# A change to a kernel

A Trainium2 kernel in raw Bass for eight cores. Each change is traced through the code before it is run; then its result is given, and at the end why.

## The inputs

From the reference program:

~~~python
kernel_name = 'mk_adaln_d1_jaxref_1024_5a232f'
~~~

The reference program's inputs, by name, type and shape, before any split over the cores:

~~~text
L0_attn_x: float32 [8, 4096, 1024]
L0_attn_norm1_w: float32 [1024]
L0_attn_norm1_b: float32 [1024]
L0_attn_wq: float32 [1024, 1024]
L0_attn_bq: float32 [1024]
L0_attn_wk: float32 [1024, 1024]
L0_attn_bk: float32 [1024]
L0_attn_wv: float32 [1024, 1024]
L0_attn_bv: float32 [1024]
L0_attn_wg: float32 [1024, 1024]
L0_attn_bg: float32 [1024]
L0_attn_wo: float32 [1024, 1024]
L0_attn_bo: float32 [1024]
L0_attn_gn_w: float32 [1024]
L0_attn_gn_b: float32 [1024]
L0_attn_norm2_w: float32 [1024]
L0_attn_norm2_b: float32 [1024]
L0_attn_w_in: float32 [1024, 5460]
L0_attn_b_in: float32 [5460]
L0_attn_w_out: float32 [2730, 1024]
L0_attn_b_out: float32 [1024]
L0_ffn_gamma1: float32 [1024]
L0_ffn_Wq: float32 [1024, 1024]
L0_ffn_bq: float32 [1024]
L0_ffn_Wdown: float32 [1024, 64]
L0_ffn_bdown: float32 [64]
L0_ffn_Wup: float32 [64, 2048]
L0_ffn_bup: float32 [2048]
L0_ffn_Wo: float32 [1024, 1024]
L0_ffn_bo: float32 [1024]
L0_ffn_gamma2: float32 [1024]
L0_ffn_Wg: float32 [1024, 8]
L0_ffn_bg: float32 [8]
L0_ffn_We: float32 [8, 1024, 1024]
L0_c: float32 [8, 1024]
L0_wmod: float32 [1024, 6144]
~~~

## The kernel

This version passes the check below. Parts that the changes do not touch are left out, as marked.

~~~python
import contextlib
import numpy as np
import concourse.bass as bass
import concourse.mybir as mybir
from concourse.bass_utils import run_bass_kernel_spmd
F32 = mybir.dt.float32
BF16 = mybir.dt.bfloat16
AF = mybir.ActivationFunctionType
ALU = mybir.AluOpType
AXL = mybir.AxisListType
D = 1024
NCH = 8
H = 16
HD = 64
T = 4096
TT = 256
NT = T // TT
CB = 128
NHID = 2730
NPD = 2816
NPC = 22
EPS1 = 1e-5
EPSR = 1e-6
INVD = 1.0 / D
def _gamma():
    return 1.0 - 2.0 ** (-5.0 - np.arange(H, dtype=np.float64))
def host_consts():
    gam = _gamma()
    n = np.arange(CB, dtype=np.float64)
    DT = np.zeros((128, H * 128), np.float32)
# ... lines 31 to 34 left out
    GCOLW = np.zeros((128, 1024), np.float32)
# ... lines 36 to 38 left out
    GROW = np.zeros((128, 8 * 128), np.float32)
# ... lines 40 to 42 left out
    GBLK = np.zeros((128, 8), np.float32)
# ... lines 44 to 49 left out
def fmv(v):
    return np.ascontiguousarray(np.asarray(v, np.float32).reshape(-1, 128).T)
# ... lines 52 to 66 left out
    def __init__(self, sems):
        self.sems, self.count = sems, {}
    def on(self, engine):
        self.engine = engine
        return self
    def go(self, ins, name):
        ins.then_inc(self.sems[name], 1)
        self.count[name] = self.count.get(name, 0) + 1
        self.name = name
    def settle(self):
        self.engine.wait_ge(self.sems[self.name], self.count[self.name])
    def __call__(self, ins, name):
        self.go(ins, name)
        self.settle()
def build(nc):
    def din(name, shape, dt=F32):
        return nc.dram_tensor(name, list(shape), dt, kind="ExternalInput").ap()
# ... lines 84 to 95 left out
    FMV = {"w1": NCH, "b1": NCH, "w2": NCH, "b2": NCH, "bq": NCH, "bk": NCH, "bg": NCH, "gnw": NCH,
# ... lines 97 to 101 left out
    ROWS = ("bv", "bo", "b_out")
    row_h = {k: din("row_" + k, [1, D]) for k in ROWS}
    CN = host_consts()
    cons_h = {k: din(k, v.shape) for k, v in CN.items()}
    out_h = nc.dram_tensor("out", [T, D], F32, kind="ExternalOutput").ap()
    def dsc(name, shape, dt=F32):
        return nc.dram_tensor(name, list(shape), dt, kind="Internal").ap()
    xb_s = dsc("xb_s", [T, D])
    x1_s = dsc("x1_s", [T, D])
    xf_s = dsc("xf_s", [T, D])
    MODS = ("sa", "A", "ga", "sb", "B", "gb")
    mod_s = dsc("mod_s", [6, 128, D])
    class Semaphores(dict):
        part = "s"
        def __missing__(self, name):
            self[name] = nc.alloc_semaphore(name=self.part + "_" + name)
            return self[name]
    S = Semaphores()
    dve_turn, act_turn, pool_turn = InTurn(S), InTurn(S), InTurn(S)
    def next_part(name):
        nc.clear_and_free_semaphores(list(S.values()))
        nc.all_engine_barrier()
        S.clear()
        S.part = name
        for turn in (dve_turn, act_turn, pool_turn):
            turn.count.clear()
    big = contextlib.ExitStack()
    def sb(name, shape, dt, stack):
        return stack.enter_context(nc.sbuf_tensor(name, list(shape), dt))
    NSUB = T // 128
    identb = sb("identb", [128, 128], BF16, big)
# ... lines 133 to 140 left out
    pb = [big.enter_context(nc.psum_tensor(f"pb{i}", [128, 512], F32)) for i in range(8)]
    fm = lambda k: fmt[k]
# ... lines 143 to 146 left out
    GCOLW = sb("sb_GCOLW", [128, D], BF16, wst)
    GBLK = sb("GBLK", [128, 8], F32, wst)
# ... lines 149 to 160 left out
    def strip_load(e, s, lo, hi, name):
        if s >= 3:
            e.wait_ge(S["mod_mm"], s - 2)
        e.dma_start(
            out=wstrips[s % 3][:].rearrange("p (c n) -> p c n", n=512)[:, lo:hi, :],
            in_=wmod_h[:, 512 * s:512 * (s + 1)].rearrange("(c p) n -> p c n", p=128)[:, lo:hi, :],
        ).then_inc(S[name + str(s % 3)], 16)
    def s_sync(e):
# ... lines 169 to 175 left out
        for k in FMV:
            e.dma_start(out=fm(k)[:], in_=fmv_h[k]).then_inc(S["small"], 16)
        e.dma_start(out=fbdown[:], in_=fbdown_h).then_inc(S["small"], 16)
        e.dma_start(out=GBLK[:], in_=cons_h["GBLKc"]).then_inc(S["small"], 16)
# ... lines 180 to 185 left out
        e.wait_ge(S["modst"], 16 * 4)
        e.wait_ge(S["small"], 16 * (2 + len(FMV)))
    def s_pool(e):
        for k in ("wq", "wk", "wv", "wg", "wo"):
            e.dma_start(out=wsb[k][:].rearrange("p (c n) -> p c n", n=D),
                        in_=W_h[k].rearrange("(c p) n -> p c n", p=128)).then_inc(S["w_ld"], 16)
        for dst, src in ((DTc, cons_h["DTc"]), (GROWc, cons_h["GROWc"]), (GCOLW, cons_h["GCOLWc"]),
                         (identb, cons_h["identc"])):
            e.dma_start(out=dst[:], in_=src).then_inc(S["w_ld"], 16)
        e.wait_ge(S["w_ld"], 16 * 9)
    def s_act(e):
        do = act_turn.on(e)
        e.wait_ge(S["cvec"], 16)
        do(e.activation(out=siluc[:], in_=c_sb[:], func=AF.Silu), "siluc")
# ... lines 200 to 209 left out
    def s_dve(e):
        do = dve_turn.on(e)
        e.wait_ge(S["siluc"], 1)
        do(e.tensor_copy(out=crep[:].rearrange("p (k m) -> p k m", m=128),
                         in_=siluc[:].unsqueeze(2).broadcast_to([128, 8, 128])), "crep")
# ... lines 215 to 220 left out
        for k, f in (("bv", browf), ("bo", browf), ("b_out", browf2)):
# ... lines 222 to 225 left out
            do(e.tensor_tensor(out=t[lo, :], in0=f[lo, :], in1=brhi[lo, :], op=ALU.subtract), "va")
        e.wait_ge(S["small"], 16 * (2 + len(FMV)))
        do(e.tensor_scalar_mul(out=fm("bq")[:], in0=fm("bq")[:], scalar1=0.125), "va")
        do(e.tensor_scalar_mul(out=fm("f_bq")[:], in0=fm("f_bq")[:], scalar1=0.125), "va")
# ... lines 230 to 238 left out
    def s_pe(e):
        e.wait_ge(S["crep"], 1)
        for s in range(12):
            e.wait_ge(S["stripS" + str(s % 3)], 16 * (s // 3 + 1))
            e.wait_ge(S["stripA" + str(s % 3)], 16 * (s // 3 + 1))
            if s >= 4:
                e.wait_ge(S["modE"], s - 3)
            for k in range(NCH):
                mm = e.matmul(pb[s % 4][:], crep[:, 128 * k:128 * (k + 1)],
                              wstrips[s % 3][:, 512 * k:512 * (k + 1)],
                              start=(k == 0), stop=(k == NCH - 1))
            mm.then_inc(S["mod_mm"], 1)
# ... lines 251 to 260 left out
    NH = 8
    hs = [sb("r_hs%d" % i, [128, D], F32, p1s) for i in range(NH)]
    hrs = [sb("r_hrs%d" % i, [128, D], BF16, p1s) for i in range(4)]
# ... lines 264 to 270 left out
    G = sb("r_G", [128, 512], F32, p1s)
# ... lines 272 to 281 left out
    SLOTS = range(-7, NSUB + 3)
# ... lines 283 to 287 left out
        tau, k = tiled(s)
# ... lines 289 to 298 left out
    def p1_sync(e):
# ... lines 300 to 311 left out
        for i in range(NH):
            e.wait_ge(S["xbst%d" % i], 16 * (NSUB // NH))
    def p1_pe(e):
        ring = []
        def ring_bank(freed):
            g = len(ring)
            if g >= 2:
                e.wait_ge(S[ring[g - 2][0]], ring[g - 2][1])
            ring.append(freed)
            return pb[2 + g % 2]
        def scores(s, half):
            q, k = tv(qf[s // 2 % 2]), tv(kf[s // 2 % 2])
            t0 = 128 * (s % 2)
            e.wait_ge(S["pE"], 28 * (s // 2) + 16)
            if 4 * s + 2 * half:
                e.wait_ge(S["sp"], 4 * s + 2 * half)
            for jj in range(4):
                j = 4 * half + jj
                for hh in range(2):
                    mm = e.matmul(pb[hh][:, 128 * jj:128 * (jj + 1)],
                                  k[64 * hh:64 * (hh + 1), j, t0:t0 + 128],
                                  q[64 * hh:64 * (hh + 1), j, t0:t0 + 128],
                                  start=True, stop=True, tile_position=(64 * hh, 0))
                    if jj == 3:
                        mm.then_inc(S["St"], 1)
# ... lines 337 to 352 left out
        def project_fm(tau, key, base):
            xv = tv(xnT[tau % 2])
            e.wait_ge(S["xTE"], 8 * (tau + 1))
            for j in range(NCH):
                bank = ring_bank(("pE", 28 * tau + base + j + 1))
                for kc in range(NCH):
                    mm = e.matmul(bank[:, 0:TT], wv_[key][:, kc, 128 * j:128 * (j + 1)], xv[:, kc, :],
                                  start=(kc == 0), stop=(kc == NCH - 1))
                mm.then_inc(S["pj"], 1)
        def project_v(tau):
            xv = tv(xnT[tau % 2])
            for i in range(4):
                b, hf = i // 2, i % 2
                bank = ring_bank(("pE", 28 * tau + 16 + i + 1))
                for kc in range(NCH):
                    e.matmul(bank[:, 0:512], xv[:, kc, 128 * b:128 * (b + 1)],
                             wv_["wv"][:, kc, 512 * hf:512 * (hf + 1)], start=(kc == 0), stop=False)
                e.matmul(bank[:, 0:512], sel_rows("bv"), bias_rows("bv", hf),
                         start=False, stop=True).then_inc(S["pj"], 1)
        def key_transposes(s):
            tau, k = tiled(s)
            if tile_ok(tau) and k == 0:
                e.wait_ge(S["xTE"], 8 * tau + 4)
            if s:
                e.wait_ge(S["G"], s)
            for j in range(NCH):
                tr = e.transpose(pb[4][:].bitcast(BF16)[:, 128 * j:128 * (j + 1)],
                                 tv(kf[s // 2 % 2])[:, j, 128 * (s % 2):128 * (s % 2 + 1)], identb[:])
            tr.then_inc(S["kT"], 1)
        def output(n):
            w = wf[:].rearrange("p (c t) -> p c t", t=128)
            e.wait_ge(S["gt"], n + 1)
            for hf in range(2):
                bank = ring_bank(("xb", 2 * n + hf + 1))
                for c in range(NCH):
                    e.matmul(bank[:, 0:512], w[:, c, :], wv_["wo"][:, c, 512 * hf:512 * (hf + 1)],
                             start=(c == 0), stop=False)
                e.matmul(bank[:, 0:512], sel_rows("bo"), bias_rows("bo", hf),
                         start=False, stop=True).then_inc(S["wo"], 1)
        def gate_transposes(n):
            e.wait_ge(S["gn"], 16 * (n + 1))
            if n:
                e.wait_ge(S["gTE"], 8 * n)
            e.wait_ge(S["xTE"], 8 * min((n + 1) // 2 + 2, NT))
            for c in range(NCH):
                tr = e.transpose(pb[5][:].bitcast(BF16)[:, 128 * c:128 * (c + 1)],
                                 gnb[:, 128 * c:128 * (c + 1)], identb[:])
            tr.then_inc(S["gT"], 1)
# ... lines 401 to 449 left out
        do = act_turn.on(e)
        pe_group = {}
        def evict(out, n, func, **kw):
            g = pe_group["n"] = pe_group.get("n", 0) + 1
            e.wait_ge(S["pj"], g)
            bank = pb[2 + ring_of[g - 1] % 2]
            do.go(e.activation(out=out, in_=bank[:, 0:n], func=func, **kw), "pE")
        def normalise(n, h):
            do.go(e.activation(out=gnb[:, 64 * h:64 * (h + 1)],
                               in_=pb[6 + h // 8][:, 64 * (h % 8):64 * (h % 8 + 1)], func=AF.Identity,
                               scale=gst[:, 64 + h:65 + h], bias=gst[:, 80 + h:81 + h]), "gn")
# ... lines 461 to 560 left out
        do = dve_turn.on(e)
        do(e.memset(G[:], 0.0), "va")
        do(e.memset(Gbd[:], 0.0), "zero")
        def masked(s, half):
            for hh in range(2):
                o = 128 * (8 * hh + 4 * half)
                e.wait_ge(S["St"], 4 * s + 2 * half + 2)
                do.go(e.tensor_tensor(out=spt[:, o:o + 512], in0=pb[hh][:], in1=DTc[:, o:o + 512],
                                      op=ALU.mult), "sp")
# ... lines 570 to 689 left out
    def p2_sync(e):
        def load_norm(n):
            if n >= 4:
                e.wait_ge(S["nrm"], n - 3)
            e.dma_start(out=xb2[n % 4][:], in_=xb_s[128 * n:128 * (n + 1), :],
                        ).then_inc(S["xb%d" % (n % 4)], 16)
        def half(dram, h):
            return dram[128 * (h // 2):128 * (h // 2 + 1), 512 * (h % 2):512 * (h % 2 + 1)]
        def load_residual(h):
            if h >= 2:
                e.wait_ge(S["x1"], h - 1)
            e.dma_start(out=xr2[h % 2][:], in_=half(x_h, h)).then_inc(S["xr%d" % (h % 2)], 16)
            if h >= 3:
                e.wait_ge(S["x1st%d" % (h % 3)], 16 * (h // 3))
            e.dma_start(out=xo2[h % 3][:], in_=half(xb_s, h)).then_inc(S["xo%d" % (h % 3)], 16)
# ... lines 705 to 718 left out
        for i in range(3):
            e.wait_ge(S["x1st%d" % i], 16 * len(range(i, 2 * NSUB, 3)))
    def p2_pool(e):
        for i in range(11):
            e.dma_start(out=winv[:, :, 512 * i:512 * (i + 1)],
                        in_=winp_h[:, 512 * i:512 * (i + 1)].rearrange("(c p) n -> p c n", p=128),
                        ).then_inc(S["winp%d" % i], 16)
        e.dma_start(out=woutv, in_=woutp_h.rearrange("(c p) n -> p c n", p=128)).then_inc(S["wout"], 16)
        e.wait_ge(S["wout"], 16)
    def p2_pe(e):
        def norm_transposes(t, fills):
            for f in fills:
                if f == 0:
                    e.wait_ge(S["nrm"], 4 * (t + 1))
                if 4 * t + f >= 2:
                    e.wait_ge(S["xTE"], 2 * (4 * t + f - 1))
                for c in range(2):
                    for i in range(4):
                        tr = e.transpose(
                            pb[4 + f % 2][:].bitcast(BF16)[:, 512 * c + 128 * i:512 * c + 128 * (i + 1)],
                            nr2[i][:, 128 * (2 * f + c):128 * (2 * f + c + 1)], identb[:])
                tr.then_inc(S["xT"], 1)
        def output(t, i):
            n = 4 * t + i
            if i == 0:
                e.wait_ge(S["sv"], NPC * (t + 1))
            if n == 0:
                e.wait_ge(S["wout"], 16)
            for hf in range(2):
                bank = pb[6 + hf]
                if n:
                    e.wait_ge(S["ps"], 2 * (n - 1) + hf + 1)
                for j in range(NPC):
                    e.matmul(bank[:, 0:512], sv3[:, j, 128 * i:128 * (i + 1)],
                             woutv[:, j, 512 * hf:512 * (hf + 1)], start=(j == 0), stop=False)
                e.matmul(bank[:, 0:512], sel_rows("b_out"), bias_rows("b_out", hf),
                         start=False, stop=True).then_inc(S["wo"], 1)
# ... lines 756 to 777 left out
    def p2_act(e):
        do = act_turn.on(e)
        def rstd(t):
            e.wait_ge(S["bn"], 4 * (t + 1))
            if t:
                e.wait_ge(S["nrm"], 4 * t)
            do(e.activation(out=ln2[:], in_=mv2[:].rearrange("p (i k) -> p i k", k=2)[:, :, 1],
                            func=AF.Ln, bias=np.float32(EPS1)), "aa")
            do.go(e.activation(out=rs2[:], in_=ln2[:], func=AF.Exp, scale=np.float32(-0.5)), "rs")
        def norm_out(t):
            if t:
                e.wait_ge(S["uv"], 2 * NPC * t)
            for f in range(4):
                e.wait_ge(S["xT"], 4 * t + f + 1)
                for c in range(2):
                    ch = 2 * f + c
                    do.go(e.activation(out=xt2v[:, ch, :],
                                       in_=pb[4 + f % 2][:].bitcast(BF16)[:, 512 * c:512 * (c + 1)],
                                       func=AF.Identity, scale=fm("w2")[:, ch:ch + 1],
                                       bias=fm("b2")[:, ch:ch + 1]), "xTE")
        rstd(0)
        norm_out(0)
        for t in range(NT2):
            for j in range(NPC):
# ... lines 802 to 805 left out
                do.go(e.activation(out=su2[m % 2][:], in_=pb[2 * (j % 2)][:, 0:TT2], func=AF.Silu,
                                   bias=fm("cuv")[:, 2 * j:2 * j + 1]), "su")
                if j == 11 and t + 1 < NT2:
                    rstd(t + 1)
            if t + 1 < NT2:
                norm_out(t + 1)
    def p2_dve(e):
        do = dve_turn.on(e)
        def stats(n):
            i = n % 4
            e.wait_ge(S["xb%d" % i], 16 * (n // 4 + 1))
            if n >= 4:
                e.wait_ge(S["rs"], n // 4)
            for hf in range(2):
                do(e.bn_stats(out=bst2[:, 6 * hf:6 * (hf + 1)],
                              in_=xb2[i][:, 512 * hf:512 * (hf + 1)]), "va")
            do(e.bn_aggr(out=mv2[:, 2 * i:2 * i + 2], in_=bst2[:]), "bn")
        def normalise(n):
            i = n % 4
            e.wait_ge(S["rs"], n // 4 + 1)
            if n >= 4:
                e.wait_ge(S["xT"], 4 * (n // 4))
            do.go(e.tensor_scalar(out=nr2[i][:], in0=xb2[i][:], scalar1=mv2[:, 2 * i:2 * i + 1],
                                  scalar2=rs2[:, i:i + 1], op0=ALU.subtract, op1=ALU.mult), "nrm")
# ... lines 830 to 833 left out
        for t in range(NT2):
            if t:
                e.wait_ge(S["wo"], 8 * t)
            for j in range(NPC):
# ... lines 838 to 840 left out
                do.go(e.scalar_tensor_tensor(out=sv3[:, j, :], in0=pb[2 * (j % 2) + 1][:, 0:TT2],
                                             scalar=fm("cuv")[:, 2 * j + 1:2 * j + 2],
                                             in1=su2[m % 2][:], op0=ALU.add, op1=ALU.mult), "sv")
                if t + 1 < NT2 and j in (2, 4, 6, 8):
                    stats(4 * (t + 1) + j // 2 - 1)
                if t + 1 < NT2 and j in (14, 16, 18, 20):
                    normalise(4 * (t + 1) + j // 2 - 7)
            for h in range(8 * t, 8 * t + 8):
# ... lines 849 to 852 left out
                e.wait_ge(S["wo"], h + 1)
                do(e.tensor_tensor(out=o, in0=pb[6 + h % 2][:, 0:512], in1=o, op=ALU.add), "ps")
                do(e.tensor_tensor(out=o, in0=o, in1=garep[:, cols], op=ALU.mult), "va")
                e.wait_ge(S["xr%d" % (h % 2)], 16 * (h // 2 + 1))
                do.go(e.tensor_tensor(out=o, in0=o, in1=xr2[h % 2][:], op=ALU.add), "x1")
    with nc.Block() as blk:
        blk.sync(p2_sync)
# ... lines 860 to 867 left out
    p3s = contextlib.ExitStack()
# ... lines 869 to 871 left out
    fWo_sb = sb("fWo_sb", [128, NCH * D], BF16, p3s)
    Brep = sb("Brep", [128, D], F32, p3s)
    sbrep = sb("sbrep", [128, D], F32, p3s)
    borep = sb("borep", [128, D], F32, p3s)
    qmask = sb("qmask", [128, 64], F32, p3s)
    x1b = [sb("x1b%d" % i, [128, D], F32, p3s) for i in range(3)]
    hbs = [sb("hb%d" % i, [128, D], F32, p3s) for i in range(7)]
    hrs = [sb("hr%d" % i, [128, D], BF16, p3s) for i in range(4)]
    hnT = [sb("hnT%d" % i, [128, NCH * TT], BF16, p3s) for i in range(2)]
    Qs = [sb("Qs%d" % i, [128, NCH * TT], BF16, p3s) for i in range(2)]
    Kc = [sb("Kc%d" % i, [128, 2 * NCH * TT], BF16, p3s) for i in range(2)]
    Vf = sb("Vf", [128, NCH * TT], BF16, p3s)
    VT = [sb("VT%d" % i, [128, NCH * TT], BF16, p3s) for i in range(2)]
    z_bf = sb("z_bf", [HD, TT], BF16, p3s)
    Sm = sb("Sm", [128, D], F32, p3s)
    Pm = sb("Pm", [128, D], BF16, p3s)
    PT = [sb("PT%d" % i, [128, D], BF16, p3s) for i in range(2)]
    Of = [sb("Of%d" % i, [128, D], BF16, p3s) for i in range(2)]
    sq_junk = sb("sq_junk", [128, D], BF16, p3s)
    bst = sb("bst", [128, 12], F32, p3s)
    mv = sb("mv", [128, 4 * 2], F32, p3s)
# ... lines 893 to 896 left out
    smx = sb("smx", [128, 48], F32, p3s)
    wqv = fWq_sb[:].rearrange("p (c n) -> p c n", n=D)
    wdv = fWd_sb[:].rearrange("p (c n) -> p c n", n=HD)
    wov = fWo_sb[:].rearrange("p (c n) -> p c n", n=D)
    Smv = Sm[:].rearrange("p (g c) -> p g c", c=64)
    Pmv = Pm[:].rearrange("p (g c) -> p g c", c=64)
    SLOTS = range(-6, NSUB + 1)
    tiled = lambda s: (s // 2 + 1, s % 2)
    def p3_sync(e):
        e.dma_start(out=borep[:], in_=fborep_h).then_inc(S["k3"], 16)
        e.dma_start(out=qmask[:], in_=cons_h["qmaskc"]).then_inc(S["k3"], 16)
        e.dma_start(out=Brep[:], in_=mod_s[4]).then_inc(S["k3"], 16)
        e.dma_start(out=sbrep[:], in_=mod_s[3]).then_inc(S["k3"], 16)
        for s in SLOTS:
            n = s + 6
            if n < NSUB:
                if n >= 3:
                    e.wait_ge(S["h3"], n - 2)
                e.dma_start(out=x1b[n % 3][:], in_=x1_s[128 * n:128 * (n + 1), :],
                            ).then_inc(S["x13_%d" % (n % 3)], 16)
            if s >= 1:
                n = s - 1
                e.wait_ge(S["xf3"], 2 * n + 2)
                e.dma_start(out=xf_s[128 * n:128 * (n + 1), :], in_=hbs[n % 7][:],
                            ).then_inc(S["xf3st%d" % (n % 7)], 16)
        for i in range(7):
            e.wait_ge(S["xf3st%d" % i], 16 * len(range(i, NSUB, 7)))
    def p3_pe(e):
        def head_transposes(tau):
            for b in range(2):
                if tau:
                    e.wait_ge(S["vTE3"], 2 * tau)
                for c in range(4):
                    for k in range(2):
                        s = 2 * tau + k
                        if b + c == 0:
                            e.wait_ge(S["hr3"], s + 1)
                        tr = e.transpose(
                            pb[4 + 3 * b][:].bitcast(BF16)[:, 256 * c + 128 * k:256 * c + 128 * (k + 1)],
                            hrs[s % 4][:, 128 * (4 * b + c):128 * (4 * b + c + 1)], identb[:])
                tr.then_inc(S["hT3"], 1)
        def project(tau, k):
            hv = hnT[tau % 2][:].rearrange("p (c t) -> p c t", t=TT)
            n = 33 * tau + 17 * k
            if k == 0:
                e.wait_ge(S["hTE3"], 8 * (tau + 1))
                if n:
                    e.wait_ge(S["pE3"], n - 1)
                for kc in range(NCH):
                    mm = e.matmul(pb[2 + n % 2][0:HD, 0:TT], wdv[:, kc, :], hv[:, kc, :],
                                  start=(kc == 0), stop=(kc == NCH - 1))
                mm.then_inc(S["pj3"], 1)
                n += 1
            for j in range(4 * k, 4 * k + 4):
                if n >= 2:
                    e.wait_ge(S["pE3"], n - 1)
                for kc in range(NCH):
                    mm = e.matmul(pb[2 + n % 2][:, 0:TT], wqv[:, kc, 128 * j:128 * (j + 1)],
                                  hv[:, kc, :], start=(kc == 0), stop=(kc == NCH - 1))
                mm.then_inc(S["pj3"], 1)
                n += 1
                for kind in range(3):
                    e.wait_ge(S["pE3"], max(n - 1, 33 * tau + 1))
                    e.matmul(pb[2 + n % 2][:, 0:TT],
                             fWu_sb[:, D * kind + 128 * j:D * kind + 128 * (j + 1)], z_bf[:],
                             start=True, stop=True).then_inc(S["pj3"], 1)
                    n += 1
        def value_transposes(tau):
            e.wait_ge(S["pE3"], 33 * (tau + 1))
            e.wait_ge(S["hTE3"], 8 * (tau + 1))
            if tau:
                e.wait_ge(S["OE3"], 8 * tau)
            for b in range(2):
                for g in range(8):
                    tr = e.transpose(pb[4 + 3 * b][:].bitcast(BF16)[:, 128 * g:128 * (g + 1)],
                                     Vf[:, 128 * (8 * b + g):128 * (8 * b + g + 1)], identb[:])
                tr.then_inc(S["vT3"], 1)
        def scores(s):
            q, kk = Qs[s // 2 % 2], Kc[s // 2 % 2]
            e.wait_ge(S["pE3"], 33 * (s // 2 + 1))
            if s:
                e.wait_ge(S["Sm3"], 2 * s)
            for g in range(8):
                for q4 in range(4):
                    quad = 32 * (s % 2) + 4 * g + q4
                    for par in range(2):
                        mm = e.matmul(
                            pb[par][32 * q4:32 * (q4 + 1), 64 * g:64 * (g + 1)],
                            q[64 * par:64 * (par + 1), 32 * quad:32 * (quad + 1)],
                            kk[64 * par:64 * (par + 1), 64 * quad:64 * (quad + 1)],
                            start=True, stop=True, tile_position=(64 * par, 32 * q4))
                        if g == 7 and q4 == 3:
                            mm.then_inc(S["S3"], 1)
        def values(s):
            v, p = VT[s // 2 % 2], PT[s % 2]
            e.wait_ge(S["vTE3"], 2 * (s // 2 + 1))
            e.wait_ge(S["PT3"], s + 1)
            e.wait_ge(S["hTE3"], 8 * min(s // 2 + 2, NT))
            if s:
                e.wait_ge(S["xf3"], 2 * s)
            for g in range(8):
                vo = 128 * (8 * (s % 2) + g)
                for par in range(2):
                    for sw in range(2):
                        vc, pc = vo + 64 * (par ^ sw), 64 * (8 * par + g) + 32 * sw
                        for q4 in range(4):
                            rows = slice(32 * q4, 32 * (q4 + 1))
                            mm = e.matmul(pb[4 + q4][64 * par:64 * (par + 1), 32 * g:32 * (g + 1)],
                                          v[rows, vc:vc + 64], p[rows, pc:pc + 32],
                                          start=(sw == 0), stop=(sw == 1),
                                          tile_position=(32 * q4, 64 * par))
                            if g == 7 and par + sw == 2:
                                mm.then_inc(S["O3"], 1)
        def output(s):
            o = Of[s % 2][:].rearrange("p (j t) -> p j t", t=128)
            e.wait_ge(S["OE3"], 4 * s + 4)
            for hf in range(2):
                for j in range(NCH):
                    mm = e.matmul(pb[5 + hf][:, 0:512], o[:, j, :], wov[:, j, 512 * hf:512 * (hf + 1)],
                                  start=(j == 0), stop=(j == NCH - 1))
                mm.then_inc(S["wo3"], 1)
        e.wait_ge(S["w3"], 16 * 4)
        for s in SLOTS:
            tau, k = tiled(s)
            if 0 <= s < NSUB:
                scores(s)
            if 0 <= s < NSUB and k == 0:
                value_transposes(s // 2)
            if s >= 1:
                output(s - 1)
            if 0 <= tau < NT:
                if k == 0:
                    head_transposes(tau)
                project(tau, k)
            if 0 <= s < NSUB:
                values(s)
    def p3_act(e):
        do = act_turn.on(e)
        def head_out(tau, b):
            hv = hnT[tau % 2][:].rearrange("p (c t) -> p c t", t=TT)
            e.wait_ge(S["hT3"], 2 * tau + b + 1)
            if tau >= 2 and b == 0:
                e.wait_ge(S["pj3"], 33 * (tau - 1))
            for c in range(4):
                do.go(e.activation(out=hv[:, 4 * b + c, :],
                                   in_=pb[4 + 3 * b][:].bitcast(BF16)[:, 256 * c:256 * (c + 1)],
                                   func=AF.Copy, scale=fm("gamma1")[:, 4 * b + c:4 * b + c + 1]), "hTE3")
        def project_out(tau, k):
            qv3 = Qs[tau % 2][:].rearrange("p (q j t) -> p q j t", t=4, j=NCH)
            kv3 = Kc[tau % 2][:].rearrange("p (q s j t) -> p q s j t", s=2, t=4, j=NCH)
            vv3 = Vf[:].rearrange("p (q j t) -> p q j t", t=4, j=NCH)
            n = 33 * tau + 17 * k
            if k == 0:
                e.wait_ge(S["pj3"], n + 1)
                do.go(e.activation(out=z_bf[:], in_=pb[2 + n % 2][0:HD, 0:TT], func=AF.Identity,
                                   bias=fbdown[:]), "pE3")
                n += 1
                if tau >= 2:
                    e.wait_ge(S["S3"], 4 * (tau - 1))
            if tau and k == 0:
                e.wait_ge(S["vT3"], 2 * tau)
            for j in range(4 * k, 4 * k + 4):
                e.wait_ge(S["pj3"], n + 1)
                quads = lambda bank: bank[:, 0:TT].rearrange("p (q t) -> p q t", t=4)
                do.go(e.activation(out=qv3[:, :, j], in_=quads(pb[2 + n % 2]), func=AF.Identity,
                                   scale=np.float32(0.125), bias=fm("f_bq")[:, j:j + 1]), "pE3")
                n += 1
                for kind in range(3):
                    e.wait_ge(S["pj3"], n + 1)
                    dst = vv3[:, :, j] if kind == 2 else kv3[:, :, kind, j]
                    do.go(e.activation(out=dst, in_=quads(pb[2 + n % 2]), func=AF.Identity,
                                       bias=fm("f_bup")[:, 8 * kind + j:8 * kind + j + 1]), "pE3")
                    n += 1
        def values_out(tau):
            if tau >= 2:
                e.wait_ge(S["O3"], 8 * (tau - 1))
            for b in range(2):
                e.wait_ge(S["vT3"], 2 * tau + b + 1)
                do.go(e.activation(out=VT[tau % 2][:, D * b:D * (b + 1)],
                                   in_=pb[4 + 3 * b][:].bitcast(BF16)[:, 0:D], func=AF.Copy), "vTE3")
        for s in SLOTS:
            tau, k = tiled(s)
            proj = 0 <= tau < NT
            if 0 <= s < NSUB and k == 0:
                values_out(s // 2)
            if proj and k == 0:
                head_out(tau, 0)
            if 0 <= s < NSUB:
                e.wait_ge(S["sub3"], s + 1)
                do.go(e.activation(out=Sm[:], in_=Sm[:], func=AF.Exp), "exp3")
            if proj:
                if k == 0:
                    head_out(tau, 1)
                project_out(tau, k)
            if 0 <= s + 4 < NSUB:
                n = s + 4
                i = n % 4
                e.wait_ge(S["h3"], n + 1)
                do(e.activation(out=sq_junk[:], in_=hbs[n % 7][:], func=AF.Square,
                                accum_out=ssq3[:, i:i + 1]), "aa")
                do(e.activation(out=ln3[:, i:i + 1], in_=ssq3[:, i:i + 1], func=AF.Ln,
                                scale=np.float32(INVD), bias=np.float32(EPSR)), "aa")
                do(e.activation(out=rho3[:, i:i + 1], in_=ln3[:, i:i + 1], func=AF.Exp,
                                scale=np.float32(-0.5)), "aa")
                if n >= 4:
                    e.wait_ge(S["hT3"], 2 * ((n - 4) // 2 + 1))
                do.go(e.activation(out=hrs[i][:], in_=hbs[n % 7][:], func=AF.Copy,
                                   scale=rho3[:, i:i + 1]), "hr3")
            if 0 <= s + 5 < NSUB:
                n = s + 5
                i = n % 4
                e.wait_ge(S["bn3"], n + 1)
                do(e.activation(out=ln3[:, 4 + i:5 + i], in_=mv[:, 2 * i + 1:2 * i + 2], func=AF.Ln,
                                bias=np.float32(EPS1)), "aa")
                do.go(e.activation(out=rstd3[:, i:i + 1], in_=ln3[:, 4 + i:5 + i], func=AF.Exp,
                                   scale=np.float32(-0.5)), "rs3")
    def p3_dve(e):
        do = dve_turn.on(e)
        e.wait_ge(S["k3"], 16 * 4)
        for s in SLOTS:
            if s >= 1:
                n = s - 1
                ov = Of[n % 2][:].rearrange("p (j g q t) -> p g q j t", g=8, q=4, t=4)
                if n >= 2:
                    e.wait_ge(S["wo3"], 2 * (n - 1))
                for q4 in range(4):
                    e.wait_ge(S["O3"], 4 * n + 4)
                    do.go(e.tensor_copy(
                        out=ov[:, :, q4],
                        in_=pb[4 + q4][:, 0:256].rearrange("p (g j t) -> p g j t", t=4, j=NCH)), "OE3")
            if 0 <= s < NSUB:
                for hb in range(2):
                    e.wait_ge(S["S3"], 2 * s + 2)
                    do(e.tensor_tensor(
                        out=Smv[:, 8 * hb:8 * (hb + 1), :],
                        in0=pb[hb][:, 0:512].rearrange("p (g c) -> p g c", c=64),
                        in1=qmask[:].unsqueeze(1).broadcast_to([128, 8, 64]), op=ALU.add), "Sm3")
                do(e.reduce_max(out=smx[:, 0:16], in_=Smv, axis=AXL.X), "va")
                do(e.tensor_tensor(out=Smv, in0=Smv,
                                   in1=smx[:, 0:16].unsqueeze(2).broadcast_to([128, 16, 64]),
                                   op=ALU.subtract), "sub3")
            if s >= 1:
                n = s - 1
                e.wait_ge(S["hb3"], n + 1)
                for hf in range(2):
                    e.wait_ge(S["wo3"], 2 * n + hf + 1)
                    do.go(e.tensor_tensor(out=hbs[n % 7][:, 512 * hf:512 * (hf + 1)],
                                          in0=pb[5 + hf][:, 0:512],
                                          in1=hbs[n % 7][:, 512 * hf:512 * (hf + 1)], op=ALU.add), "xf3")
            if 0 <= s + 4 < NSUB:
                n = s + 4
                i = n % 4
                e.wait_ge(S["rs3"], n + 1)
                if n >= 7:
                    e.wait_ge(S["xf3st%d" % (n % 7)], 16 * (n // 7))
                do(e.scalar_tensor_tensor(out=hbs[n % 7][:], in0=x1b[n % 3][:],
                                          scalar=mv[:, 2 * i:2 * i + 1], in1=Brep[:],
                                          op0=ALU.subtract, op1=ALU.mult), "va")
                do(e.scalar_tensor_tensor(out=hbs[n % 7][:], in0=hbs[n % 7][:],
                                          scalar=rstd3[:, i:i + 1], in1=sbrep[:],
                                          op0=ALU.mult, op1=ALU.add), "h3")
            if 0 <= s < NSUB:
                e.wait_ge(S["exp3"], s + 1)
                do(e.reduce_sum(out=smx[:, 16:32], in_=Smv, axis=AXL.X), "va")
                do(e.reciprocal(out=smx[:, 32:48], in_=smx[:, 16:32]), "va")
                do(e.tensor_tensor(out=Pmv, in0=Smv,
                                   in1=smx[:, 32:48].unsqueeze(2).broadcast_to([128, 16, 64]),
                                   op=ALU.mult), "va")
                if s >= 2:
                    e.wait_ge(S["O3"], 4 * (s - 1))
                do(e.transpose(out=PT[s % 2][:], in_=Pm[:]), "PT3")
            if 0 <= s + 5 < NSUB:
                n = s + 5
                i = n % 4
                e.wait_ge(S["x13_%d" % (n % 3)], 16 * (n // 3 + 1))
                for hf in range(2):
                    do(e.bn_stats(out=bst[:, 6 * hf:6 * (hf + 1)],
                                  in_=x1b[n % 3][:, 512 * hf:512 * (hf + 1)]), "va")
                do(e.bn_aggr(out=mv[:, 2 * i:2 * i + 2], in_=bst[:]), "bn3")
    def p3_pool(e):
# ... lines 1177 to 1181 left out
            e.dma_start(out=we_sb[x][:].rearrange("p (c n) -> p c n", n=D),
                        in_=fWe_h[x].rearrange("(c p) n -> p c n", p=128)).then_inc(S["we%d" % x], 16)
        do = pool_turn.on(e)
        e.wait_ge(S["k3"], 16 * 4)
        for n in range(NSUB):
            e.wait_ge(S["hr3"], n + 1)
            do.go(e.tensor_tensor(out=hbs[n % 7][:], in0=hbs[n % 7][:], in1=borep[:], op=ALU.add), "hb3")
        e.wait_ge(S["w3"], 16 * 4)
    with nc.Block() as blk:
        blk.sync(p3_sync)
        blk.gpsimd(p3_pool)
        blk.vector(p3_dve)
        blk.scalar(p3_act)
# ... lines 1195 to 1197 left out
    NM = T // 512
# ... lines 1199 to 1216 left out
    NG = 64
    PREP = 5
    def p4_sync(e):
        e.dma_start(out=bgrep[:], in_=fbgrep_h).then_inc(S["k4"], 16)
        e.dma_start(out=gbrep[:], in_=mod_s[5]).then_inc(S["gb4"], 16)
        def load(m):
            if m >= 2:
                e.wait_ge(S["out%d" % (m % 2)], 64 * (m // 2))
            e.dma_start(out=accs[m % 2][:].rearrange("p (s n) -> p s n", n=D),
                        in_=xf_s[512 * m:512 * (m + 1), :].rearrange("(s p) n -> p s n", p=128),
                        ).then_inc(S["xf4_%d" % (m % 2)], 16)
        def load_x1(n):
            if n >= 2:
                e.wait_ge(S["fin4"], n - 1)
            e.dma_start(out=x14[n % 2][:], in_=x1_s[128 * n:128 * (n + 1), :],
                        ).then_inc(S["x14_%d" % (n % 2)], 16)
        def store(n):
            e.wait_ge(S["fin4"], n + 1)
            e.dma_start(out=out_h[128 * n:128 * (n + 1), :],
                        in_=accs[n // 4 % 2][:, D * (n % 4):D * (n % 4 + 1)],
                        ).then_inc(S["out%d" % (n // 4 % 2)], 16)
# ... lines 1238 to 1251 left out
    def p4_pe(e):
        def prepare(m):
            for c in range(NCH):
                bank = pb[6 + c // 2 % 2]
                half = bank[:].bitcast(BF16)[:, 512 * (c % 2):512 * (c % 2 + 1)]
                n = 8 * m + c
                if c % 2 == 0 and n >= 4:
                    e.wait_ge(S["hTE4"], n - 2)
                if m and c == 0:
                    e.wait_ge(S["lg4"], m)
                for i in range(4):
                    if c == 0:
                        e.wait_ge(S["hr4"], 4 * m + i + 1)
                    tr = e.transpose(half[:, 128 * i:128 * (i + 1)],
                                     hr4[i][:, 128 * c:128 * (c + 1)], identb[:])
                tr.then_inc(S["hT4"], 1)
            hv = h2T[m % 2][:].rearrange("p (c t) -> p c t", t=512)
            e.wait_ge(S["hTE4"], 8 * (m + 1))
            for i in range(4):
# ... lines 1271 to 1294 left out
        do = act_turn.on(e)
# ... lines 1296 to 1322 left out
        do = dve_turn.on(e)
# ... lines 1324 to 1355 left out
        do = pool_turn.on(e)
# ... lines 1357 to 1379 left out
def pair_columns(w):
    w = w.reshape(-1, NCH, 2, 2, HD)
    return np.ascontiguousarray(np.concatenate(
        [v.reshape(-1, D) for v in (w[:, :, :, 0], w[:, :, ::-1, 0], w[:, :, :, 1])], axis=1))
def fm_pairs(b):
    return np.ascontiguousarray(pair_columns(b).reshape(3 * NCH, 128).T)
def make_shared(inputs):
# ... lines 1387 to 1390 left out
    CN = host_consts()
# ... lines 1392 to 1425 left out
~~~

## The check

Each version is built for the chip and then run in the instruction-level simulator with its race detector on. The run must end, and the outputs must be finite and agree with the reference within bounds. A version can fail by a data race, a semaphore race, a deadlock, NaN or inf, wrong values, a read of memory that it has not written, or a refusal by the build. The simulator fills memory that was never written with NaN and refuses most reads of bytes that still belong to an earlier tile. The race detector takes semaphore waits and drains, with what follows from them, as order. Queue order serves between TensorE's matmuls and transposes, except in the row-tile case below; on another engine it does not order a compute instruction's write after an earlier compute instruction's read, whatever the distance. It also counts as data races, when nothing orders them, two engines on one PSUM bank and 32-partition quadrant, reads included; two matmuls from different row tiles of one tiling mode into one bank and quadrant; and two Pool instructions in which different Q7 cores both read or both write the same 16 partitions, the cores being counted from each operand's start partition. A wait on an engine's compute instruction covers its earlier compute instructions. Most reads of SBUF or PSUM bytes last written under another tensor's name are refused, padding included.

## Change 1, to the kernel above

~~~diff
--- before.py
+++ after.py
@@ -875,12 +875,12 @@
     borep = sb("borep", [128, D], F32, p3s)
     qmask = sb("qmask", [128, 64], F32, p3s)
     x1b = [sb("x1b%d" % i, [128, D], F32, p3s) for i in range(3)]
-    hbs = [sb("hb%d" % i, [128, D], F32, p3s) for i in range(7)]
+    hbs = [sb("hb%d" % i, [128, D], F32, p3s) for i in range(8)]
     hrs = [sb("hr%d" % i, [128, D], BF16, p3s) for i in range(4)]
     hnT = [sb("hnT%d" % i, [128, NCH * TT], BF16, p3s) for i in range(2)]
     Qs = [sb("Qs%d" % i, [128, NCH * TT], BF16, p3s) for i in range(2)]
     Kc = [sb("Kc%d" % i, [128, 2 * NCH * TT], BF16, p3s) for i in range(2)]
-    Vf = sb("Vf", [128, NCH * TT], BF16, p3s)
+    Vf = [sb("Vf%d" % i, [128, NCH * TT], BF16, p3s) for i in range(2)]
     VT = [sb("VT%d" % i, [128, NCH * TT], BF16, p3s) for i in range(2)]
     z_bf = sb("z_bf", [HD, TT], BF16, p3s)
     Sm = sb("Sm", [128, D], F32, p3s)
@@ -900,7 +900,7 @@
     wov = fWo_sb[:].rearrange("p (c n) -> p c n", n=D)
     Smv = Sm[:].rearrange("p (g c) -> p g c", c=64)
     Pmv = Pm[:].rearrange("p (g c) -> p g c", c=64)
-    SLOTS = range(-6, NSUB + 1)
+    SLOTS = range(-7, NSUB + 1)
     tiled = lambda s: (s // 2 + 1, s % 2)
     def p3_sync(e):
         e.dma_start(out=borep[:], in_=fborep_h).then_inc(S["k3"], 16)
@@ -908,7 +908,7 @@
         e.dma_start(out=Brep[:], in_=mod_s[4]).then_inc(S["k3"], 16)
         e.dma_start(out=sbrep[:], in_=mod_s[3]).then_inc(S["k3"], 16)
         for s in SLOTS:
-            n = s + 6
+            n = s + 7
             if n < NSUB:
                 if n >= 3:
                     e.wait_ge(S["h3"], n - 2)
@@ -917,28 +917,30 @@
             if s >= 1:
                 n = s - 1
                 e.wait_ge(S["xf3"], 2 * n + 2)
-                e.dma_start(out=xf_s[128 * n:128 * (n + 1), :], in_=hbs[n % 7][:],
-                            ).then_inc(S["xf3st%d" % (n % 7)], 16)
-        for i in range(7):
-            e.wait_ge(S["xf3st%d" % i], 16 * len(range(i, NSUB, 7)))
+                e.dma_start(out=xf_s[128 * n:128 * (n + 1), :], in_=hbs[n % 8][:],
+                            ).then_inc(S["xf3st%d" % (n % 8)], 16)
+        for i in range(8):
+            e.wait_ge(S["xf3st%d" % i], 16 * (NSUB // 8))
     def p3_pe(e):
         def head_transposes(tau):
+            s = 2 * tau - 3
             for b in range(2):
-                if tau:
-                    e.wait_ge(S["vTE3"], 2 * tau)
+                if s >= 1:
+                    e.wait_ge(S["OE3"], 4 * s)
+                    e.wait_ge(S["vTE3"], 2 * (s // 2 + 1))
                 for c in range(4):
                     for k in range(2):
-                        s = 2 * tau + k
+                        n = 2 * tau + k
                         if b + c == 0:
-                            e.wait_ge(S["hr3"], s + 1)
+                            e.wait_ge(S["hr3"], n + 1)
                         tr = e.transpose(
                             pb[4 + 3 * b][:].bitcast(BF16)[:, 256 * c + 128 * k:256 * c + 128 * (k + 1)],
-                            hrs[s % 4][:, 128 * (4 * b + c):128 * (4 * b + c + 1)], identb[:])
+                            hrs[n % 4][:, 128 * (4 * b + c):128 * (4 * b + c + 1)], identb[:])
                 tr.then_inc(S["hT3"], 1)
-        def project(tau, k):
+        def project(tau, k, part):
             hv = hnT[tau % 2][:].rearrange("p (c t) -> p c t", t=TT)
             n = 33 * tau + 17 * k
-            if k == 0:
+            if part == 0 and k == 0:
                 e.wait_ge(S["hTE3"], 8 * (tau + 1))
                 if n:
                     e.wait_ge(S["pE3"], n - 1)
@@ -946,8 +948,8 @@
                     mm = e.matmul(pb[2 + n % 2][0:HD, 0:TT], wdv[:, kc, :], hv[:, kc, :],
                                   start=(kc == 0), stop=(kc == NCH - 1))
                 mm.then_inc(S["pj3"], 1)
-                n += 1
-            for j in range(4 * k, 4 * k + 4):
+            n += 1 - k + 8 * part
+            for j in range(4 * k + 2 * part, 4 * k + 2 * part + 2):
                 if n >= 2:
                     e.wait_ge(S["pE3"], n - 1)
                 for kc in range(NCH):
@@ -965,11 +967,11 @@
             e.wait_ge(S["pE3"], 33 * (tau + 1))
             e.wait_ge(S["hTE3"], 8 * (tau + 1))
             if tau:
-                e.wait_ge(S["OE3"], 8 * tau)
+                e.wait_ge(S["OE3"], 4 * 2 * tau)
             for b in range(2):
                 for g in range(8):
                     tr = e.transpose(pb[4 + 3 * b][:].bitcast(BF16)[:, 128 * g:128 * (g + 1)],
-                                     Vf[:, 128 * (8 * b + g):128 * (8 * b + g + 1)], identb[:])
+                                     Vf[tau % 2][:, 128 * (8 * b + g):128 * (8 * b + g + 1)], identb[:])
                 tr.then_inc(S["vT3"], 1)
         def scores(s):
             q, kk = Qs[s // 2 % 2], Kc[s // 2 % 2]
@@ -991,7 +993,7 @@
             v, p = VT[s // 2 % 2], PT[s % 2]
             e.wait_ge(S["vTE3"], 2 * (s // 2 + 1))
             e.wait_ge(S["PT3"], s + 1)
-            e.wait_ge(S["hTE3"], 8 * min(s // 2 + 2, NT))
+            e.wait_ge(S["hTE3"], 8 * min((s + 3) // 2 + 1, NT))
             if s:
                 e.wait_ge(S["xf3"], 2 * s)
             for g in range(8):
@@ -1018,44 +1020,47 @@
         e.wait_ge(S["w3"], 16 * 4)
         for s in SLOTS:
             tau, k = tiled(s)
+            if s >= 1:
+                values(s - 1)
             if 0 <= s < NSUB:
                 scores(s)
+            if 0 <= tau < NT:
+                project(tau, k, 0)
             if 0 <= s < NSUB and k == 0:
                 value_transposes(s // 2)
+            if k == 1 and 0 <= tau + 1 < NT:
+                head_transposes(tau + 1)
             if s >= 1:
                 output(s - 1)
             if 0 <= tau < NT:
-                if k == 0:
-                    head_transposes(tau)
-                project(tau, k)
-            if 0 <= s < NSUB:
-                values(s)
+                project(tau, k, 1)
     def p3_act(e):
         do = act_turn.on(e)
-        def head_out(tau, b):
+        def head_out(tau):
             hv = hnT[tau % 2][:].rearrange("p (c t) -> p c t", t=TT)
-            e.wait_ge(S["hT3"], 2 * tau + b + 1)
-            if tau >= 2 and b == 0:
+            if tau >= 2:
                 e.wait_ge(S["pj3"], 33 * (tau - 1))
-            for c in range(4):
-                do.go(e.activation(out=hv[:, 4 * b + c, :],
-                                   in_=pb[4 + 3 * b][:].bitcast(BF16)[:, 256 * c:256 * (c + 1)],
-                                   func=AF.Copy, scale=fm("gamma1")[:, 4 * b + c:4 * b + c + 1]), "hTE3")
-        def project_out(tau, k):
+            for b in range(2):
+                e.wait_ge(S["hT3"], 2 * tau + b + 1)
+                for c in range(4):
+                    do.go(e.activation(out=hv[:, 4 * b + c, :],
+                                       in_=pb[4 + 3 * b][:].bitcast(BF16)[:, 256 * c:256 * (c + 1)],
+                                       func=AF.Copy, scale=fm("gamma1")[:, 4 * b + c:4 * b + c + 1]),
+                          "hTE3")
+        def project_out(tau, k, part):
             qv3 = Qs[tau % 2][:].rearrange("p (q j t) -> p q j t", t=4, j=NCH)
             kv3 = Kc[tau % 2][:].rearrange("p (q s j t) -> p q s j t", s=2, t=4, j=NCH)
-            vv3 = Vf[:].rearrange("p (q j t) -> p q j t", t=4, j=NCH)
+            vv3 = Vf[tau % 2][:].rearrange("p (q j t) -> p q j t", t=4, j=NCH)
             n = 33 * tau + 17 * k
-            if k == 0:
+            if k == 0 and part == 0:
                 e.wait_ge(S["pj3"], n + 1)
                 do.go(e.activation(out=z_bf[:], in_=pb[2 + n % 2][0:HD, 0:TT], func=AF.Identity,
                                    bias=fbdown[:]), "pE3")
-                n += 1
                 if tau >= 2:
                     e.wait_ge(S["S3"], 4 * (tau - 1))
-            if tau and k == 0:
-                e.wait_ge(S["vT3"], 2 * tau)
-            for j in range(4 * k, 4 * k + 4):
+                    e.wait_ge(S["vT3"], 2 * (tau - 1))
+            n += 1 - k + 8 * part
+            for j in range(4 * k + 2 * part, 4 * k + 2 * part + 2):
                 e.wait_ge(S["pj3"], n + 1)
                 quads = lambda bank: bank[:, 0:TT].rearrange("p (q t) -> p q t", t=4)
                 do.go(e.activation(out=qv3[:, :, j], in_=quads(pb[2 + n % 2]), func=AF.Identity,
@@ -1077,22 +1082,22 @@
         for s in SLOTS:
             tau, k = tiled(s)
             proj = 0 <= tau < NT
+            if proj:
+                project_out(tau, k, 0)
             if 0 <= s < NSUB and k == 0:
                 values_out(s // 2)
-            if proj and k == 0:
-                head_out(tau, 0)
+            if k == 1 and 0 <= tau + 1 < NT:
+                head_out(tau + 1)
             if 0 <= s < NSUB:
                 e.wait_ge(S["sub3"], s + 1)
                 do.go(e.activation(out=Sm[:], in_=Sm[:], func=AF.Exp), "exp3")
             if proj:
-                if k == 0:
-                    head_out(tau, 1)
-                project_out(tau, k)
-            if 0 <= s + 4 < NSUB:
-                n = s + 4
+                project_out(tau, k, 1)
+            if 0 <= s + 5 < NSUB:
+                n = s + 5
                 i = n % 4
                 e.wait_ge(S["h3"], n + 1)
-                do(e.activation(out=sq_junk[:], in_=hbs[n % 7][:], func=AF.Square,
+                do(e.activation(out=sq_junk[:], in_=hbs[n % 8][:], func=AF.Square,
                                 accum_out=ssq3[:, i:i + 1]), "aa")
                 do(e.activation(out=ln3[:, i:i + 1], in_=ssq3[:, i:i + 1], func=AF.Ln,
                                 scale=np.float32(INVD), bias=np.float32(EPSR)), "aa")
@@ -1100,10 +1105,10 @@
                                 scale=np.float32(-0.5)), "aa")
                 if n >= 4:
                     e.wait_ge(S["hT3"], 2 * ((n - 4) // 2 + 1))
-                do.go(e.activation(out=hrs[i][:], in_=hbs[n % 7][:], func=AF.Copy,
+                do.go(e.activation(out=hrs[i][:], in_=hbs[n % 8][:], func=AF.Copy,
                                    scale=rho3[:, i:i + 1]), "hr3")
-            if 0 <= s + 5 < NSUB:
-                n = s + 5
+            if 0 <= s + 6 < NSUB:
+                n = s + 6
                 i = n % 4
                 e.wait_ge(S["bn3"], n + 1)
                 do(e.activation(out=ln3[:, 4 + i:5 + i], in_=mv[:, 2 * i + 1:2 * i + 2], func=AF.Ln,
@@ -1135,24 +1140,16 @@
                 do(e.tensor_tensor(out=Smv, in0=Smv,
                                    in1=smx[:, 0:16].unsqueeze(2).broadcast_to([128, 16, 64]),
                                    op=ALU.subtract), "sub3")
-            if s >= 1:
-                n = s - 1
-                e.wait_ge(S["hb3"], n + 1)
-                for hf in range(2):
-                    e.wait_ge(S["wo3"], 2 * n + hf + 1)
-                    do.go(e.tensor_tensor(out=hbs[n % 7][:, 512 * hf:512 * (hf + 1)],
-                                          in0=pb[5 + hf][:, 0:512],
-                                          in1=hbs[n % 7][:, 512 * hf:512 * (hf + 1)], op=ALU.add), "xf3")
-            if 0 <= s + 4 < NSUB:
-                n = s + 4
+            if 0 <= s + 5 < NSUB:
+                n = s + 5
                 i = n % 4
                 e.wait_ge(S["rs3"], n + 1)
                 if n >= 7:
-                    e.wait_ge(S["xf3st%d" % (n % 7)], 16 * (n // 7))
-                do(e.scalar_tensor_tensor(out=hbs[n % 7][:], in0=x1b[n % 3][:],
+                    e.wait_ge(S["xf3st%d" % (n % 8)], 16 * (n // 7))
+                do(e.scalar_tensor_tensor(out=hbs[n % 8][:], in0=x1b[n % 3][:],
                                           scalar=mv[:, 2 * i:2 * i + 1], in1=Brep[:],
                                           op0=ALU.subtract, op1=ALU.mult), "va")
-                do(e.scalar_tensor_tensor(out=hbs[n % 7][:], in0=hbs[n % 7][:],
+                do(e.scalar_tensor_tensor(out=hbs[n % 8][:], in0=hbs[n % 8][:],
                                           scalar=rstd3[:, i:i + 1], in1=sbrep[:],
                                           op0=ALU.mult, op1=ALU.add), "h3")
             if 0 <= s < NSUB:
@@ -1165,8 +1162,16 @@
                 if s >= 2:
                     e.wait_ge(S["O3"], 4 * (s - 1))
                 do(e.transpose(out=PT[s % 2][:], in_=Pm[:]), "PT3")
-            if 0 <= s + 5 < NSUB:
-                n = s + 5
+            if s >= 1:
+                n = s - 1
+                e.wait_ge(S["hb3"], n + 1)
+                for hf in range(2):
+                    e.wait_ge(S["wo3"], 2 * n + hf + 1)
+                    do.go(e.tensor_tensor(out=hbs[n % 8][:, 512 * hf:512 * (hf + 1)],
+                                          in0=pb[5 + hf][:, 0:512],
+                                          in1=hbs[n % 8][:, 512 * hf:512 * (hf + 1)], op=ALU.add), "xf3")
+            if 0 <= s + 6 < NSUB:
+                n = s + 6
                 i = n % 4
                 e.wait_ge(S["x13_%d" % (n % 3)], 16 * (n // 3 + 1))
                 for hf in range(2):
@@ -1185,7 +1190,7 @@
         e.wait_ge(S["k3"], 16 * 4)
         for n in range(NSUB):
             e.wait_ge(S["hr3"], n + 1)
-            do.go(e.tensor_tensor(out=hbs[n % 7][:], in0=hbs[n % 7][:], in1=borep[:], op=ALU.add), "hb3")
+            do.go(e.tensor_tensor(out=hbs[n % 8][:], in0=hbs[n % 8][:], in1=borep[:], op=ALU.add), "hb3")
         e.wait_ge(S["w3"], 16 * 4)
     with nc.Block() as blk:
         blk.sync(p3_sync)
~~~

### Trace

1. Hunks in order.
 - `hbs` goes from 7 to 8 buffers, `Vf` from 1 to 2.
 - `SLOTS` starts at -7, and x1 loads use `n = s + 7`.
 - `xf_s` stores use `hbs[n % 8]` and `xf3st0..7`, with final waits of `16 * (NSUB // 8)`.
 - `head_transposes` has new waits on OE3 and vTE3 (banks 4 and 7).
 - `project` and `project_out` are split into parts; `Vf[tau % 2]` gets a new vT3 wait.
 - `value_transposes` respells a count and reads `Vf[tau % 2]`, and `values` has a new hTE3 count.
 - The PE slot order changes: `values(s - 1)` comes first, and `head_transposes(tau + 1)` runs on odd slots.
 - `head_out` is merged, and the ACT slot order follows PE.
 - ACT stages move to s+5 and s+6. On DVE, h3 moves to s+5, bn3 to s+6, and xf3 moves after PT3.
 - The Pool add uses `hbs[n % 8]`.

2. Space. `hbs` grows by 1024 × 4 = 4096 bytes per partition and `Vf` by 2048 × 2 = 4096. The total is not formable, since the persistent buffers and lines 869 to 871 and 893 to 896 are left out. Nothing printed shows an overflow.

3. Split counts in `project`. For k=0, part 0: n = 33·tau, the z matmul, then n += 1 - 0 + 0 gives 33·tau + 1, and j=0,1 take 8 groups. Part 1 gives 33·tau + 9, j=2,3. For k=1, part 0: 33·tau + 17 + 0, j=4,5. Part 1 gives 33·tau + 25, ending at 33·tau + 33. ACT's `project_out` uses the same arithmetic, so the pj3 and pE3 counts meet and every group appears once, in order.

4. Banks 4 and 7, early slots. `head_transposes(0)` runs in slot -3 and `head_transposes(1)` in slot -1. Does the second overwrite banks that ACT still reads? PE passed `project(0, 0, 0)` in slot -2, which has `e.wait_ge(S["hTE3"], 8 * (tau + 1))` = 8, covering both halves of head 0. In slot 0, the hTE3 wait of `value_transposes(0)` itself is only ≥ 8, while head 1 was written in slot -1. That looks too small. However, `project(1, 0, 0)` stands before it in the same slot and waits for hTE3 ≥ 16, so the order exists. The last case is tau=15 in slot 30: no head 16 exists, and its own wait for 128 suffices.

5. Banks 4 to 7 in slots 1 and 2. Slot 1: `values(0)` waits for vTE3 ≥ 2, PT3 ≥ 1 and hTE3 ≥ 8·min(2, NT) = 16. `head_transposes(2)` has s = 1 and waits for OE3 ≥ 4 and vTE3 ≥ 2, so DVE's copy of `values(0)` is over. `output(0)` into banks 5 and 6 waits for OE3 ≥ 4. Slot 2: `values(1)` waits for hTE3 ≥ 8·min(3, NT) = 24 (head 2, evicted by ACT in slot 1) and xf3 ≥ 2, which ends DVE's reads of banks 5 and 6. These accesses are ordered.

6. `Vf` with two copies. `project_out(2, 0, 0)` rewrites `Vf[0]`, last read by `value_transposes(0)`. Its wait is vT3 ≥ 2·(2-1) = 2, exactly those two increments. Qs and Kc reuse keeps S3 ≥ 4.

7. `hrs` ring of 4. n=4 is written in slot -1 after hT3 ≥ 2, which is head 0 reading n=0,1. n=6 in slot 1 waits for hT3 ≥ 4, head 1. Both heads are issued in slots -3 and -1 and need hr3 only up to 4, produced by slot -2. No cycle arises here.

8. x1 loads and statistics. n=0 loads in slot -7; bn3 for n=0 is in DVE slot -6, rs3 in ACT slot -6, h3 in DVE slot -5, hr3 in ACT slot -5. Load n=3 in slot -4 waits for h3 ≥ 1, given in slot -5. The mv column of n is rewritten four tiles later by the same DVE, whose `do` settles each instruction. The lead is consistent.

9. The `hbs` ring on DVE, with the lines
 `if n >= 7:`
 `e.wait_ge(S["xf3st%d" % (n % 8)], 16 * (n // 7))`.
 The modulus changed to 8, while the threshold and divisor stayed at 7. Does the wait still name the previous user's store? By hand:
 - n=6 (slot 1): no wait, first use of slot 6.
 - n=7 (slot 2): waits for xf3st7 ≥ 16·1.
 - n=8: xf3st0 ≥ 16, store of n=0, correct.
 - n=14: xf3st6 ≥ 32, where only store 6 (16) precedes.

10. Who raises xf3st7? Only p3_sync's `.then_inc(S["xf3st%d" % (n % 8)], 16)`, with n % 8 = 7. The first such n is 7, in slot s = 8, after `e.wait_ge(S["xf3"], 2 * n + 2)` = 16. The 15th and 16th xf3 increments come from DVE in its slot 8, for n=7. DVE is held in slot 2, so it never reaches slot 8. In slot 2 it has not even issued xf3 for n=1, because that block now stands after the h3 block. Could an old count of xf3st7 help? The name exists only from the new eighth slot in this part, and `next_part` clears the semaphores and makes new names. The count is 0.

11. How far the rest runs. Up to slot 2, DVE issues OE3 for n=1 and sub3 for s=2, then stops. PE slot 3 needs PT3 ≥ 3 for `values(2)`, which DVE gives after the h3 block, so PE waits. ACT waits for h3 ≥ 8 in slot 2. Sync slot 2 waits for xf3 ≥ 4 and holds. Pool waits for hr3 ≥ 8. Every engine is then behind DVE.

12. Remaining places, briefly. The final sync waits of 16·(32 // 8) = 64 match four stores per slot. The PT ring at s=2 waits for O3 ≥ 4, given by `values(0)` in slot 1. Moving xf3 later on DVE makes no cycle with `values(s)`, whose xf3 wait concerns the slot before.

13. Weighing. Steps 4 to 8 leave no race before slot 2. The n=7 wait on xf3st7 asks for the store of the very tile that the waiting DVE has yet to produce; this holds on every schedule and for every input. The n=14 fault is of the same sort but is never reached. A space refusal stays possible but unsupported. The forecast is a run that stops in the third part with DVE in slot 2 and the other engines waiting.

Verdict before the run: it deadlocks (chance of passing: 2 in 100).

### Result

The version deadlocked.

~~~text
DeadlockException: Deadlock detected!
simulate(): machine quiescent with 5 timeline(s) still parked — deadlock:
  Core 0: DVE waits for SP, SP waits for DVE.
  Core 0: DVE is stuck at I-21180 (EventSemaphore, just before kernel.py:1149): h_xf3st7 (Sem113) is 0 and must be >= 16. SP I-20853 (DMACopy, kernel.py:920) would add 16, but comes 25 instructions after I-20828, where SP is stuck; 3 more instructions would add to it.
  Core 0: SP is stuck at I-20828 (EventSemaphore, just before kernel.py:920): h_xf3 (Sem105) is 2 and must be >= 4. DVE I-21197 (TensorTensor, kernel.py:1170) would add 1, but comes 17 instructions after I-21180, where DVE is stuck; 61 more instructions would add to it.
  Core 0: PE is stuck at I-25247 (EventSemaphore, just before kernel.py:1006): h_PT3 (Sem126) is 2 and must be >= 3. DVE I-21193 (StreamTranspose, kernel.py:1164) would add 1, but comes 13 instructions after I-21180, where DVE is stuck; 29 more instructions would add to it.
  Core 0: PL is stuck at I-20965 (EventSemaphore, just before kernel.py:1193): h_hr3 (Sem117) is 7 and must be >= 8. ACT I-22826 (Activation, kernel.py:1108) would add 1, but comes 8 instructions after I-22818, where ACT is stuck; 24 more instructions would add to it.
  Core 0: ACT is stuck at I-22818 (EventSemaphore, just before kernel.py:1100): h_h3 (Sem104) is 7 and must be >= 8. DVE I-21183 (TensorScalarPtr, kernel.py:1152) would add 1, but comes 3 instructions after I-21180, where DVE is stuck; 24 more instructions would add to it.
~~~

## Trying a fix

Step 9 of the trace found this fault and step 10 its circle: DVE at h_xf3st7 (0, must be >= 16) is tile 7's wait in slot 2. SP, at h_xf3 2 of 4, cannot reach that store; PE, PL and ACT follow DVE. The guard and divisor must both become 8.

~~~diff
--- before.py
+++ after.py
@@ -1145,6 +1145,6 @@
                 i = n % 4
                 e.wait_ge(S["rs3"], n + 1)
-                if n >= 7:
-                    e.wait_ge(S["xf3st%d" % (n % 8)], 16 * (n // 7))
+                if n >= 8:
+                    e.wait_ge(S["xf3st%d" % (n % 8)], 16 * (n // 8))
                 do(e.scalar_tensor_tensor(out=hbs[n % 8][:], in0=x1b[n % 3][:],
                                           scalar=mv[:, 2 * i:2 * i + 1], in1=Brep[:],
~~~

Tile 7 then waits for no store, and tile n waits for the store of tile n - 8. Its xf3 is two DVE slots earlier, so the circle is gone. The build already accepted the space. Slots from 3 on are new to the simulator: the reordered bank 4 to 7 waits, the PT and hrs rings and the last slots recount consistently. A fault in left-out lines remains a small risk. Chance of passing: 93 in 100.

The patched version passed the check.

The pass confirms that no later fault stood behind this wait in the simulator; the patched version was not run on a chip. The patch cures the fault, adds no order and gives up no part of the change. One phrase goes too far: "The guard and divisor must both become 8." With the divisor at 8, tile 7 would wait for 16 * (7 // 8) = 0, so the guard could stay at 7.

## Why change 1 failed

A reuse wait on a store must place the overwrite after the store of the tile that last held the buffer, and must not count a store that itself depends on the overwrite. The rule comes from the ring's indexing in the code. Before the change `hbs`, the modulus, the guard and the divisor all had 7, so tile 7 waited for the store of tile 0. A chip would hang too: its engines synchronise only through semaphores, and this wait cannot be met.

The trace in hindsight. Steps 9 and 10 decided it, and both hold: one compares the modulus with the guard and the divisor, the other finds the only raiser of the semaphore. Step 11 forecast the places where the other engines park, and the message agrees. Step 2's doubt about space was settled by the first run, which got past the build and into the simulator. The later slots, which that run never reached, were settled by the pass.

To carry over. When a ring of buffers is resized, check the modulus, the first-reuse threshold and the divisor of every reuse wait together, and run the first tile that lands in the added slot by hand.
